# A change to a kernel

A Trainium2 kernel in Tile for eight cores. Each change is traced through the code before it is run; then its result is given, and at the end why.

## The inputs

From the reference program:

~~~python
kernel_name = 'mk_vit_tower_d1_tok_img1024_r4_2910c6'
~~~

The reference program's inputs, by name, type and shape, before any split over the cores:

~~~text
x: bfloat16 [32, 512, 256, 4]
L0_tok_weight: bfloat16 [256, 4]
L0_tok_weighted_sum: bfloat16 [256, 256]
L0_attn_Wq: bfloat16 [256, 256]
L0_attn_bq: bfloat16 [256]
L0_attn_Wk: bfloat16 [256, 256]
L0_attn_bk: bfloat16 [256]
L0_attn_Wv: bfloat16 [256, 256]
L0_attn_bv: bfloat16 [256]
L0_attn_Wo: bfloat16 [256, 256]
L0_attn_bo: bfloat16 [256]
L0_attn_Wpk: bfloat16 [256, 256]
L0_attn_bpk: bfloat16 [256]
L0_attn_Wpq: bfloat16 [256, 256]
L0_attn_bpq: bfloat16 [256]
L0_attn_rel_emb: bfloat16 [128, 256]
L0_attn_ln_g: bfloat16 [256]
L0_attn_ln_b: bfloat16 [256]
L0_ffn_router_w: bfloat16 [256, 8]
L0_ffn_router_b: bfloat16 [8]
L0_ffn_w1: bfloat16 [8, 256, 1024]
L0_ffn_b1: bfloat16 [8, 1024]
L0_ffn_w2: bfloat16 [8, 1024, 256]
L0_ffn_b2: bfloat16 [8, 256]
~~~

## The kernel

This version passes the check below.

~~~python
import math
import numpy as np
import ml_dtypes
import concourse.bass as bass
from concourse.kernels.custom_comms import mesh
from concourse import mybir
F32 = mybir.dt.float32
BF = mybir.dt.bfloat16
U32 = mybir.dt.uint32
ALU = mybir.AluOpType
ACTF = mybir.ActivationFunctionType
AX = mybir.AxisListType
NPBF = ml_dtypes.bfloat16
GROUP = [list(range(8))]
def input_shard_spec():
    return {
        "x": (("core_a", "core_b", "hbm"), None, None, None),
        "L0_ffn_w1": (("core_a", "core_b", "hbm"), None, None),
        "L0_ffn_b1": (("core_a", "core_b", "hbm"), None),
        "L0_ffn_w2": (("core_a", "core_b", "hbm"), None, None),
        "L0_ffn_b2": (("core_a", "core_b", "hbm"), None),
    }
def _bucket(r):
    a = abs(r)
    if a <= 32:
        b = r
    else:
        b = (math.ceil(math.log(a / 32) / math.log(127 / 32) * 31 - 1e-5) + 32) * (1 if r > 0 else -1)
    return min(127, max(0, b + 64))
def _consts():
    c = {}
    c["ident"] = np.eye(128)
    gx = np.zeros((128, 512))
    gy = np.zeros((128, 512))
    for w in range(512):
        gx[_bucket(255 - w), w] += 1
        gy[_bucket(w - 255), w] += 1
    gx[127] -= 1
    gy[127] -= 1
    c["gx"], c["gy"] = gx, gy
    e = np.zeros((128, 2))
    e[127, 0] = 1
    e[0, 1] = 1
    c["e2"] = e
    p = np.arange(128)
    c["rmask"] = (np.arange(8)[None, :] == 7 - (p // 16)[:, None])
    c["hmask"] = (np.arange(8)[None, :] == (p // 16)[:, None])
    sel = np.zeros((128, 4, 32))
    for q in range(128):
        j, b, r = q // 32, (q % 32) // 8, q % 8
        sel[q, b, 8 * j + r] = 1
    c["sel"] = sel.reshape(128, 128)
    c["mean"] = np.full((128, 128), 1 / 256)
    c["ones"] = np.ones((128, 128))
    c["ltri"] = (p[:, None] < p[None, :])
    c["iota"] = np.broadcast_to(np.arange(128), (128, 128))
    c["part"] = np.broadcast_to(p[:, None], (128, 4))
    return c
def rstd(nc, t):
    nc.scalar.activation(out=t[:], in_=t[:], func=ACTF.Ln)
    nc.scalar.activation(out=t[:], in_=t[:], func=ACTF.Exp, scale=-0.5)
class K:
    pass
def load_consts(tc, k, pool):
    nc = tc.nc
    for name, v in _consts().items():
        t = pool.tile([128, v.shape[1]], BF, name="c_" + name)
        d = nc.inline_tensor(np.ascontiguousarray(v.astype(NPBF)), name="const_" + name)
        nc.sync.dma_start(out=t[:], in_=d[:, :])
        setattr(k, name, t)
def load_weights(tc, k, ins, pool):
    nc = tc.nc
    for n in ("Wq", "Wk", "Wv", "Wo", "Wpk", "Wpq"):
        t = pool.tile([128, 2, 256], BF, name="w_" + n)
        nc.gpsimd.dma_start(out=t[:], in_=ins["L0_attn_" + n][:, :].rearrange("(a p) f -> p a f", p=128))
        setattr(k, n, t)
def setup_tables(tc, k, ins, keep):
    nc = tc.nc
    V = nc.vector
    with tc.sbuf_pool(name="tabs", bufs=1) as sp:
        pp = k.pp
        rel = sp.tile([128, 256], BF, name="rel")
        nc.scalar.dma_start(out=rel[:], in_=ins["L0_attn_rel_emb"][:, :])
        bc = {}
        for n in ("ln_g", "ln_b", "bpk", "bpq"):
            t = sp.tile([128, 256], BF, name="bc_" + n)
            nc.scalar.dma_start(out=t[:], in_=ins["L0_attn_" + n][:].partition_broadcast(128))
            bc[n] = t
        st = sp.tile([128, 6], F32, name="st")
        mv = sp.tile([128, 2], F32, name="mv")
        V.bn_stats(out=st[:], in_=rel[:])
        V.bn_aggr(out=mv[:], in_=st[:])
        rs = sp.tile([128, 1], F32, name="rs")
        V.tensor_scalar(out=rs[:], in0=mv[:, 1:2], scalar1=1e-5, scalar2=None, op0=ALU.add)
        rstd(nc, rs)
        re0 = sp.tile([128, 256], F32, name="re0")
        V.tensor_scalar(out=re0[:], in0=rel[:], scalar1=mv[:, 0:1], scalar2=rs[:], op0=ALU.subtract, op1=ALU.mult)
        V.tensor_tensor(out=re0[:], in0=re0[:], in1=bc["ln_g"][:], op=ALU.mult)
        re = sp.tile([128, 256], BF, name="re")
        V.tensor_tensor(out=re[:], in0=re0[:], in1=bc["ln_b"][:], op=ALU.add)
        pt = pp.tile([128, 4, 256], BF, name="pt")
        for a in range(2):
            nc.tensor.transpose(pt[:, 0, a * 128:(a + 1) * 128], re[:, a * 128:(a + 1) * 128], k.ident[:])
        reT = sp.tile([128, 256], BF, name="reT")
        V.tensor_copy(reT[:], pt[:, 0, :])
        P = {}
        for n in ("pk", "pq"):
            ps = pp.tile([128, 256], F32, name="ps_" + n, tag="sm")
            W = k.Wpk if n == "pk" else k.Wpq
            for a in range(2):
                nc.tensor.matmul(ps[:], reT[:, a * 128:(a + 1) * 128], W[:, a, :], start=(a == 0), stop=(a == 1))
            t = sp.tile([128, 256], BF, name="t_" + n)
            V.tensor_tensor(out=t[:], in0=ps[:], in1=bc["b" + n][:], op=ALU.add)
            P[n] = t
        k.tabX = nc.dram_tensor("tabX", [256, 512], BF)
        k.tabY = nc.dram_tensor("tabY", [256, 512], BF)
        dpk = sp.tile([128, 2], F32, name="dpk")
        for n, g, dram in (("pk", k.gx, k.tabX), ("pq", k.gy, k.tabY)):
            for a in range(2):
                ps = pp.tile([128, 512], F32, name="ps_tab", tag="sm")
                nc.tensor.matmul(ps[:], P[n][:, a * 128:(a + 1) * 128], g[:], start=True, stop=True)
                t = sp.tile([128, 512], BF, name="t_tab", bufs=2)
                nc.scalar.copy(t[:], ps[:])
                if n == "pk":
                    V.tensor_copy(dpk[:, a:a + 1], ps[:, 400:401])
                nc.sync.dma_start(out=dram[a * 128:(a + 1) * 128, :], in_=t[:])
        cols = sp.tile([128, 2, 3, 8], BF, name="cols")
        ps2 = pp.tile([128, 2, 2], F32, name="ps2", tag="sm")
        for a in range(2):
            nc.tensor.matmul(ps2[:, a, :], P["pq"][:, a * 128:(a + 1) * 128], k.e2[:], start=True, stop=True)
        pq2 = sp.tile([128, 2, 2], F32, name="pq2")
        V.tensor_copy(pq2[:], ps2[:])
        for a in range(2):
            V.tensor_scalar(out=cols[:, a, 0, :], in0=k.hmask[:], scalar1=dpk[:, a:a + 1], scalar2=None, op0=ALU.mult)
            for e in range(2):
                V.tensor_scalar(out=cols[:, a, 1 + e, :], in0=k.hmask[:], scalar1=pq2[:, a, e:e + 1], scalar2=None, op0=ALU.mult)
        k.WqE = keep.tile([128, 2, 16, 32], BF, name="WqE")
        k.WkE = keep.tile([128, 2, 16, 32], BF, name="WkE")
        nc.gpsimd.memset(k.WqE[:], 0.0)
        nc.gpsimd.memset(k.WkE[:], 0.0)
        pe = pp.tile([128, 2, 16, 3], F32, name="pe", tag="sm")
        for W, E, lo, hi in ((k.Wq, k.WqE, 0, 1), (k.Wk, k.WkE, 1, 3)):
            nm = "q" if lo == 0 else "k"
            for a in range(2):
                nc.gpsimd.tensor_copy(E[:, a, :, 0:16], W[:, a, :].rearrange("p (h d) -> p h d", d=16))
            wT = sp.tile([128, 2, 256], BF, name="wT" + nm)
            for a in range(2):
                for f in range(2):
                    nc.tensor.transpose(pt[:, 1 + f, a * 128:(a + 1) * 128], W[:, a, f * 128:(f + 1) * 128], k.ident[:])
            V.tensor_copy(wT[:], pt[:, 1:3, :])
            for a in range(2):
                for f in range(2):
                    for c in range(lo, hi):
                        nc.tensor.matmul(pe[:, a, 8 * f:8 * f + 8, c], wT[:, f, a * 128:(a + 1) * 128], cols[:, f, c, :], start=True, stop=True)
            for a in range(2):
                V.tensor_copy(E[:, a, :, 16 + lo:16 + hi], pe[:, a, :, lo:hi])
        bcol = sp.tile([128, 2, 2], BF, name="bcol")
        for i, n in enumerate(("bq", "bk")):
            nc.scalar.dma_start(out=bcol[:, i, :], in_=ins["L0_attn_" + n][:].rearrange("(a p) -> p a", p=128))
        pd = pp.tile([1, 3, 16], F32, name="pd", tag="sm")
        for c in range(3):
            for f in range(2):
                nc.tensor.matmul(pd[:, c, 8 * f:8 * f + 8], bcol[:, 0 if c == 0 else 1, f:f + 1], cols[:, f, c, :], start=True, stop=True)
        brow = sp.tile([1, 3, 16, 4, 32], F32, name="brow")
        V.memset(brow[:], 0.0)
        brb = sp.tile([1, 2, 256], BF, name="brb")
        for i, n in enumerate(("bq", "bk")):
            nc.scalar.dma_start(out=brb[:, i, :], in_=ins["L0_attn_" + n][:].partition_broadcast(1))
        for r in range(4):
            for v, i in ((0, 0), (1, 1), (2, 1)):
                V.tensor_copy(brow[:, v, :, r, 0:16], brb[:, i, :].rearrange("p (h d) -> p h d", d=16))
            V.tensor_copy(brow[:, 0, :, r, 16], pd[:, 0, :])
            V.memset(brow[:, 0, :, r, 17:19], 1.0)
            V.tensor_copy(brow[:, 1, :, r, 17], pd[:, 1, :])
            V.memset(brow[:, 2, :, r, 16:17], 1.0)
            V.tensor_copy(brow[:, 2, :, r, 18], pd[:, 2, :])
        one = sp.tile([1, 1], F32, name="one")
        V.memset(one[:], 1.0)
        pb = pp.tile([128, 48], F32, name="pb", tag="sm")
        for v in range(3):
            for h in range(16):
                nc.tensor.matmul(pb[:, v * 16 + h:v * 16 + h + 1], brow[:, v, h, :, :].rearrange("p a b -> p (a b)"), one[:], start=True, stop=True)
        k.bext = keep.tile([128, 48], F32, name="bext")
        V.tensor_copy(k.bext[:], pb[:])
        k.ksc = keep.tile([128, 2], F32, name="ksc")
        scd = np.ones((128, 2), np.float32)
        scd[np.arange(128) % 32 == 18, 0] = 0
        scd[np.arange(128) % 32 == 17, 1] = 0
        d = nc.inline_tensor(scd, name="const_ksc")
        nc.scalar.dma_start(out=k.ksc[:], in_=d[:, :])
        k.WoP = keep.tile([128, 16, 256], BF, name="WoP")
        nc.gpsimd.memset(k.WoP[:], 0.0)
        for b in range(4):
            nc.sync.dma_start(out=k.WoP[32 * b:32 * b + 16, :, :], in_=ins["L0_attn_Wo"][:, :].rearrange("(h d) o -> d h o", d=16))
        bvb = sp.tile([128, 2, 2], BF, name="bvb")
        nc.scalar.dma_start(out=bvb[:, 0, :], in_=ins["L0_attn_bv"][:].rearrange("(a p) -> p a", p=128))
        nc.scalar.dma_start(out=bvb[:, 1, :], in_=ins["L0_attn_bo"][:].rearrange("(a p) -> p a", p=128))
        po = pp.tile([128, 2], F32, name="po", tag="sm")
        for a in range(2):
            for f in range(2):
                nc.tensor.matmul(po[:, a:a + 1], k.Wo[:, f, a * 128:(a + 1) * 128], bvb[:, 0, f:f + 1], start=(f == 0), stop=(f == 1))
        k.bo2 = keep.tile([128, 2], F32, name="bo2")
        V.tensor_tensor(out=k.bo2[:], in0=po[:], in1=bvb[:, 1, :], op=ALU.add)
def tok_stage(tc, k, ins):
    nc = tc.nc
    V = nc.vector
    with tc.sbuf_pool(name="toks", bufs=1) as sp:
        pp = k.pp
        wsr = sp.tile([128, 2, 256], BF, name="wsr")
        nc.scalar.dma_start(out=wsr[:], in_=ins["L0_tok_weighted_sum"][:, :].rearrange("(a p) i -> p a i", p=128))
        wdb = sp.tile([128, 2, 4], BF, name="wdb")
        nc.scalar.dma_start(out=wdb[:], in_=ins["L0_tok_weight"][:, :].rearrange("(a p) d -> p a d", p=128))
        wd = sp.tile([128, 2, 4], F32, name="wd")
        V.tensor_copy(wd[:], wdb[:])
        wsT = sp.tile([128, 2, 256], BF, name="wsT")
        pw = pp.tile([128, 1024], BF, name="px", bufs=2)
        for a in range(2):
            for i in range(2):
                nc.tensor.transpose(pw[:, i * 256 + a * 128:i * 256 + (a + 1) * 128], wsr[:, a, i * 128:(i + 1) * 128], k.ident[:])
        V.tensor_copy(wsT[:], pw[:, 0:512].rearrange("p (i o) -> p i o", i=2))
        xs = []
        for c in range(4):
            xt = sp.tile([128, 4, 256, 4], BF, name="xt", bufs=2)
            eng = nc.sync if c % 2 == 0 else nc.scalar
            eng.dma_start(out=xt[:], in_=ins["x"][c, :, :, :].rearrange("(t p) i d -> p t i d", p=128))
            xs.append(xt)
        n = 0
        for c in range(4):
            xT = sp.tile([128, 2, 4, 512], BF, name="xT", bufs=2)
            for i in range(2):
                for d0 in range(0, 4, 2):
                    px = pp.tile([128, 1024], BF, name="px", bufs=2)
                    for d in (d0, d0 + 1):
                        for t in range(4):
                            o = (d - d0) * 512 + t * 128
                            nc.tensor.transpose(px[:, o:o + 128], xs[c][:, t, i * 128:(i + 1) * 128, d], k.ident[:])
                    dst = xT[:, i, d0:d0 + 2, :].rearrange("p d t -> p (d t)")
                    if n % 2 == 0:
                        V.tensor_copy(dst, px[:])
                    else:
                        nc.scalar.copy(dst, px[:])
                    n += 1
            cs = slice(c * 512, (c + 1) * 512)
            for a in range(2):
                for d in range(4):
                    ph = pp.tile([128, 512], F32, name="ph", bufs=2)
                    for i in range(2):
                        nc.tensor.matmul(ph[:], wsT[:, i, a * 128:(a + 1) * 128], xT[:, i, d, :], start=(i == 0), stop=(i == 1))
                    if d == 0:
                        nc.scalar.activation(out=k.hT[:, a, cs], in_=ph[:], func=ACTF.Copy, scale=wd[:, a, 0:1])
                    else:
                        V.scalar_tensor_tensor(out=k.hT[:, a, cs], in0=ph[:], scalar=wd[:, a, d:d + 1], in1=k.hT[:, a, cs], op0=ALU.mult, op1=ALU.add)
            hb = sp.tile([128, 2, 512], BF, name="hb", bufs=2)
            sq = sp.tile([128, 2, 512], BF, name="sq", bufs=2)
            pm = pp.tile([128, 512], F32, name="pm")
            p2 = pp.tile([128, 512], F32, name="p2", tag="p2")
            for a in range(2):
                nc.gpsimd.tensor_copy(hb[:, a, :], k.hT[:, a, cs])
                nc.scalar.activation(out=sq[:, a, :], in_=k.hT[:, a, cs], func=ACTF.Square)
            for a in range(2):
                nc.tensor.matmul(pm[:], k.mean[:], hb[:, a, :], start=(a == 0), stop=(a == 1))
                nc.tensor.matmul(p2[:], k.mean[:], sq[:, a, :], start=(a == 0), stop=(a == 1))
            ms = sp.tile([128, 512], F32, name="ms", bufs=2)
            m2 = sp.tile([128, 512], F32, name="m2", bufs=2)
            nc.scalar.copy(ms[:], pm[:])
            nc.scalar.activation(out=m2[:], in_=pm[:], func=ACTF.Square)
            V.scalar_tensor_tensor(out=m2[:], in0=p2[:], scalar=1e-5, in1=m2[:], op0=ALU.add, op1=ALU.subtract)
            rstd(nc, m2)
            for a in range(2):
                xc = sp.tile([128, 512], F32, name="xc", bufs=2)
                nc.gpsimd.tensor_tensor(out=xc[:], in0=k.hT[:, a, cs], in1=ms[:], op=ALU.subtract)
                V.tensor_tensor(out=k.xh[:, a, cs], in0=xc[:], in1=m2[:], op=ALU.mult)
            for t in range(4):
                pv = pp.tile([128, 256], F32, name="pv", tag="p2")
                for a in range(2):
                    nc.tensor.matmul(pv[:], k.xh[:, a, c * 512 + t * 128:c * 512 + (t + 1) * 128], k.Wv[:, a, :], start=(a == 0), stop=(a == 1))
                nc.scalar.copy(k.Va[:, c * 4 + t, :, 0:16], pv[:].rearrange("p (h d) -> p h d", d=16))
def attention(tc, k):
    nc = tc.nc
    V = nc.vector
    scale = 1.0 / math.sqrt(48.0)
    qd = [nc.dram_tensor(f"qd{h}", [32, 4, 512], BF) for h in range(16)]
    kd = [nc.dram_tensor(f"kd{h}", [32, 4, 512], BF) for h in range(16)]
    with tc.sbuf_pool(name="atts", bufs=1) as sp, tc.psum_pool(name="attp", bufs=1) as pp:
        qms = [sp.tile([128, 4, 512], BF, name=f"qm{i}") for i in range(3)]
        for t in qms:
            nc.gpsimd.memset(t[:], 0.0)
        def prep(h):
            st = K()
            pq = pp.tile([128, 512], F32, name="prep")
            for b in range(4):
                for a in range(2):
                    nc.tensor.matmul(pq[32 * b:32 * b + 32, :], k.WqE[:, a, h, :], k.xh[:, a, b * 512:(b + 1) * 512], start=(a == 0), stop=(a == 1))
            qs = sp.tile([128, 512], BF, name="qs", bufs=2)
            V.tensor_scalar(out=qs[:], in0=pq[:], scalar1=k.bext[:, h:h + 1], scalar2=None, op0=ALU.add)
            pk = pp.tile([128, 512], F32, name="prep")
            for b in range(4):
                for a in range(2):
                    nc.tensor.matmul(pk[32 * b:32 * b + 32, :], k.WkE[:, a, h, :], k.xh[:, a, b * 512:(b + 1) * 512], start=(a == 0), stop=(a == 1))
            st.KR = sp.tile([128, 512], BF, name="KR", bufs=3)
            st.KL = sp.tile([128, 256], BF, name="KL", bufs=3)
            V.tensor_scalar(out=st.KR[:], in0=pk[:], scalar1=k.ksc[:, 0:1], scalar2=k.bext[:, 16 + h:17 + h], op0=ALU.mult, op1=ALU.add)
            V.tensor_scalar(out=st.KL[:], in0=pk[:, 256:512], scalar1=k.ksc[:, 1:2], scalar2=k.bext[:, 32 + h:33 + h], op0=ALU.mult, op1=ALU.add)
            st.Qm = qms[h % 3]
            for b in range(4):
                nc.sync.dma_start(out=st.Qm[32 * b:32 * b + 32, b, :], in_=qs[32 * b:32 * b + 32, :])
            out = []
            for nm, src, dram in (("q", qs, qd[h]), ("k", st.KR, kd[h])):
                nc.sync.dma_start(out=dram[:, :, :].rearrange("r b t -> b r t"), in_=src[:])
                rep = sp.tile([128, 4, 512], BF, name="rep" + nm, bufs=2)
                a0 = dram[:, :, :]
                nc.sync.dma_start(out=rep[:].rearrange("p b t -> p (b t)"), in_=bass.AP(tensor=a0.tensor, offset=0, ap=[[0, 8], [2048, 16], [1, 2048]]))
                dg = sp.tile([128, 64, 4, 8], BF, name="dg" + nm, bufs=2)
                m = k.rmask[:]
                mb = bass.AP(tensor=m.tensor, offset=m.offset, ap=[list(m.ap[0]), [0, 64], [1, 8]])
                for b in range(4):
                    nc.gpsimd.tensor_tensor(out=dg[:, :, b, :], in0=rep[:, b, :].rearrange("p (g r) -> p g r", r=8), in1=mb, op=ALU.mult)
                out.append(dg)
            st.Qd, st.Kd = out
            st.WX = sp.tile([128, 504], BF, name="WX", bufs=2)
            st.WY = sp.tile([128, 448], BF, name="WY", bufs=2)
            for W, tab, n in ((st.WX, k.tabX, 504), (st.WY, k.tabY, 448)):
                a0 = tab[:, :]
                nc.sync.dma_start(out=W[:], in_=bass.AP(tensor=a0.tensor, offset=h * 16 * 512, ap=[[1, 8], [512, 16], [1, n]]))
            return st
        def win(t):
            kt = t // 4
            return max(0, 128 * kt - 128), min(512, 32 * t + 154)
        def ystage(st):
            st.Y = []
            for t in range(16):
                ws, we = win(t)
                w = we - ws
                py = pp.tile([128, 512], F32, name="py", bufs=2)
                for j in range(4):
                    g = 4 * t + j
                    i0 = ws - 8 * g + 248
                    nc.tensor.matmul(py[32 * j:32 * j + 32, 0:w], st.Kd[:, g, :, :].rearrange("p b r -> p (b r)"), st.WY[:, i0:i0 + w], start=True, stop=True)
                ys = sp.tile([128, w], BF, name=f"ys{t}", bufs=2)
                V.tensor_copy(ys[:], py[:, 0:w])
                st.Y.append(ys)
        def sblock(st, ps, kt, qt):
            L = qt < kt - 1
            band = abs(qt - kt) <= 1
            lhsT = st.KL[:, kt * 128 - 256:kt * 128 - 128] if L else st.KR[:, kt * 128:(kt + 1) * 128]
            ops = []
            if band:
                for gl in range(16):
                    o = 8 * (16 * qt + gl) - 128 * kt
                    ops.append((ps[:].rearrange("p (b q) -> p b q", b=4)[:, :, 8 * gl:8 * gl + 8], st.WX[:, 248 - o:376 - o], st.Qd[:, 16 * qt + gl, :, :]))
                for t in range(4 * kt, 4 * kt + 4):
                    ws, we = win(t)
                    lo, hi = max(ws, 128 * qt), min(we, 128 * qt + 128)
                    if hi <= lo:
                        continue
                    for b in range(4):
                        o0 = b * 128 + lo - 128 * qt
                        p0 = 32 * (t % 4)
                        ops.append((ps[p0:p0 + 32, o0:o0 + hi - lo], k.sel[:, 32 * b:32 * b + 32], st.Y[t][:, lo - ws:hi - ws]))
            nc.tensor.matmul(ps[:].rearrange("p (b q) -> p b q", b=4), lhsT, st.Qm[:, :, qt * 128:(qt + 1) * 128], start=True, stop=True)
            for n, (o, l, r) in enumerate(ops):
                nc.tensor.matmul(o, l, r, start=False, stop=True, skip_group_check=True)
        shuf = [16 + (i % 16) for i in range(32)]
        sts = {0: prep(0)}
        ystage(sts[0])
        sts[1] = prep(1)
        for h in range(16):
            st = sts.pop(h)
            cx = pp.tile([128, 512], F32, name="cx")
            for qt in range(4):
                for k0 in range(0, 4, 2):
                    ps = pp.tile([128, 1024], F32, name="ps", bufs=2)
                    for kk in range(2):
                        sblock(st, ps[:, 512 * kk:512 * kk + 512], k0 + kk, qt)
                    pr = sp.tile([128, 1024], BF, name="pr", bufs=4)
                    nc.scalar.activation(out=pr[:], in_=ps[:], func=ACTF.Exp, scale=scale)
                    for kk in range(2):
                        for b in range(4):
                            nc.tensor.matmul(cx[32 * b:32 * b + 32, qt * 128:(qt + 1) * 128], k.Va[:, b * 4 + k0 + kk, h, :], pr[:, kk * 512 + b * 128:kk * 512 + (b + 1) * 128],
                                             start=(k0 + kk == 0), stop=(k0 + kk == 3), skip_group_check=True)
                if qt == 0 and h + 1 < 16:
                    ystage(sts[h + 1])
                if qt == 1 and h + 2 < 16:
                    sts[h + 2] = prep(h + 2)
            sh = sp.tile([128, 512], F32, name="sh", bufs=2)
            V.stream_shuffle(out=sh[:], in_=cx[:], mask=shuf)
            V.reciprocal(out=sh[:], in_=sh[:])
            V.tensor_tensor(out=k.cn[:, h, :], in0=cx[:], in1=sh[:], op=ALU.mult)
def out_proj(tc, k):
    nc = tc.nc
    V = nc.vector
    with tc.psum_pool(name="wop", bufs=1) as pp:
        for a in range(2):
            pss = [pp.tile([128, 512], F32, name=f"wo{b}", bufs=2) for b in range(4)]
            for h in range(16):
                for b in range(4):
                    nc.tensor.matmul(pss[b][:], k.WoP[32 * b:32 * b + 32, h, a * 128:(a + 1) * 128], k.cn[32 * b:32 * b + 32, h, :], start=(h == 0), stop=(h == 15))
            for b in range(4):
                cs = slice(b * 512, (b + 1) * 512)
                V.scalar_tensor_tensor(out=k.hT[:, a, cs], in0=pss[b][:], scalar=k.bo2[:, a:a + 1], in1=k.hT[:, a, cs], op0=ALU.add, op1=ALU.add)
def front(tc, ins, k, keep):
    nc = tc.nc
    load_consts(tc, k, keep)
    load_weights(tc, k, ins, keep)
    k.hT = keep.tile([128, 2, 2048], F32, name="hT")
    with tc.sbuf_pool(name="mid", bufs=1) as mid:
        k.xh = mid.tile([128, 2, 2048], BF, name="xh")
        k.Va = mid.tile([128, 16, 16, 32], BF, name="Va")
        nc.gpsimd.memset(k.Va[:], 1.0)
        k.cn = mid.tile([128, 16, 512], BF, name="cn")
        with tc.psum_pool(name="pre", bufs=1) as k.pp:
            setup_tables(tc, k, ins, mid)
            tok_stage(tc, k, ins)
        attention(tc, k)
        out_proj(tc, k)
def load_ffn(tc, k, ins, keep):
    nc = tc.nc
    k.w1 = keep.tile([128, 2, 1024], BF, name="w1")
    nc.gpsimd.dma_start(out=k.w1[:], in_=ins["L0_ffn_w1"][0, :, :].rearrange("(a p) f -> p a f", p=128))
    k.w2 = keep.tile([128, 8, 256], BF, name="w2")
    nc.gpsimd.dma_start(out=k.w2[:], in_=ins["L0_ffn_w2"][0, :, :].rearrange("(a p) f -> p a f", p=128))
    b1 = keep.tile([128, 8], BF, name="b1b")
    nc.gpsimd.dma_start(out=b1[:], in_=ins["L0_ffn_b1"][0, :].rearrange("(a p) -> p a", p=128))
    k.b1 = keep.tile([128, 8], F32, name="b1")
    nc.gpsimd.tensor_copy(k.b1[:], b1[:])
    k.b2 = keep.tile([128, 256], BF, name="b2")
    nc.gpsimd.dma_start(out=k.b2[:], in_=ins["L0_ffn_b2"][0, :].partition_broadcast(128))
    k.rwb = keep.tile([128, 2, 8], BF, name="rwb")
    nc.gpsimd.dma_start(out=k.rwb[:], in_=ins["L0_ffn_router_w"][:, :].rearrange("(a p) e -> p a e", p=128))
    k.rb = keep.tile([128, 8], BF, name="rb")
    nc.gpsimd.dma_start(out=k.rb[:], in_=ins["L0_ffn_router_b"][:].partition_broadcast(128))
def post(tc, ins, outs, k):
    nc = tc.nc
    V = nc.vector
    hown = nc.dram_tensor("hown", [2048, 256], BF)
    hall = nc.dram_tensor("hall", [16384, 256], BF)
    out2 = outs[0][:, :, :].rearrange("b s d -> (b s) d")
    with tc.sbuf_pool(name="posts", bufs=1) as sp, tc.psum_pool(name="postp", bufs=1) as pp:
        hb = sp.tile([128, 2, 2048], BF, name="hb")
        sq = sp.tile([128, 2, 2048], BF, name="sq2")
        for a in range(2):
            nc.gpsimd.tensor_copy(hb[:, a, :], k.hT[:, a, :])
            nc.scalar.activation(out=sq[:, a, :], in_=k.hT[:, a, :], func=ACTF.Square)
        ht = sp.tile([128, 16, 256], BF, name="ht")
        for t in range(0, 16, 4):
            pt = pp.tile([128, 4, 256], BF, name="pt", bufs=2)
            for u in range(4):
                for a in range(2):
                    nc.tensor.transpose(pt[:, u, a * 128:(a + 1) * 128], hb[:, a, (t + u) * 128:(t + u + 1) * 128], k.ident[:])
            V.tensor_copy(ht[:, t:t + 4, :], pt[:])
        nc.sync.dma_start(out=hown[:, :].rearrange("(t p) d -> p t d", p=128), in_=ht[:])
        pS = pp.tile([128, 8], F32, name="pS", tag="sm")
        for a in range(2):
            nc.tensor.matmul(pS[:], k.mean[:], k.rwb[:, a, :], start=(a == 0), stop=(a == 1))
        rwc = sp.tile([128, 2, 9], F32, name="rwc")
        V.memset(rwc[:, :, 8:9], 1.0 / 256)
        for a in range(2):
            V.tensor_tensor(out=rwc[:, a, 0:8], in0=k.rwb[:, a, :], in1=pS[:], op=ALU.subtract)
        pl = pp.tile([128, 16, 10], F32, name="pl", tag="sm")
        for t in range(16):
            ts = slice(t * 128, (t + 1) * 128)
            for a in range(2):
                nc.tensor.matmul(pl[:, t, 0:9], k.hT[:, a, ts], rwc[:, a, :], start=(a == 0), stop=(a == 1))
            for a in range(2):
                nc.tensor.matmul(pl[:, t, 9:10], sq[:, a, ts], k.mean[:, 0:1], start=(a == 0), stop=(a == 1))
        lg = sp.tile([128, 16, 10], F32, name="lg")
        V.tensor_copy(lg[:], pl[:])
        rs = sp.tile([128, 16], F32, name="rs2")
        V.tensor_tensor(out=rs[:], in0=lg[:, :, 8], in1=lg[:, :, 8], op=ALU.mult)
        V.scalar_tensor_tensor(out=rs[:], in0=lg[:, :, 9], scalar=1e-5, in1=rs[:], op0=ALU.add, op1=ALU.subtract)
        rstd(nc, rs)
        def bc(ap, dims):
            return bass.AP(tensor=ap.tensor, offset=ap.offset, ap=[list(ap.ap[0])] + dims)
        z = sp.tile([128, 16, 8], F32, name="z")
        V.tensor_tensor(out=z[:], in0=lg[:, :, 0:8], in1=bc(rs[:], [[1, 16], [0, 8]]), op=ALU.mult)
        V.tensor_tensor(out=z[:], in0=z[:], in1=bc(k.rb[:], [[0, 16], [1, 8]]), op=ALU.add)
        mx = sp.tile([128, 16], F32, name="mx")
        V.tensor_reduce(out=mx[:], in_=z[:], axis=AX.X, op=ALU.max)
        V.tensor_tensor(out=z[:], in0=z[:], in1=bc(mx[:], [[1, 16], [0, 8]]), op=ALU.subtract)
        ez = sp.tile([128, 16, 8], F32, name="ez")
        nc.scalar.activation(out=ez[:], in_=z[:], func=ACTF.Exp)
        V.tensor_reduce(out=mx[:], in_=ez[:], axis=AX.X, op=ALU.add)
        V.reciprocal(out=mx[:], in_=mx[:])
        sc = sp.tile([128, 8, 16], F32, name="sc")
        V.tensor_tensor(out=sc[:].rearrange("p e t -> p t e"), in0=ez[:], in1=bc(mx[:], [[1, 16], [0, 8]]), op=ALU.mult)
        scx = sp.tile([128, 8, 16], F32, name="scx")
        mesh.tile_mesh_alltoall_device(tc, scx[:], sc[:], replica_groups=GROUP)
        mesh.tile_mesh_allgather_device(tc, hall[:, :], hown[:, :], replica_groups=GROUP)
        nc.scalar.dma_start(out=out2, in_=hall[:, :])
        s = scx[:].rearrange("p r t -> p (r t)")
        T = 7
        lo = sp.tile([128, 1], F32, name="lo")
        V.memset(lo[:], 0.0)
        thr = sp.tile([128, T], F32, name="thr")
        cnt = sp.tile([128, T], F32, name="cnt")
        cntb = sp.tile([128, T], BF, name="cntb")
        junk = sp.tile([128, 128], BF, name="junk")
        ns = sp.tile([128, 1], F32, name="ns")
        nj = sp.tile([128, T], F32, name="nj")
        step = 0.125
        for it in range(10):
            V.tensor_scalar(out=thr[:], in0=k.iota[:, 1:T + 1], scalar1=step, scalar2=lo[:], op0=ALU.mult, op1=ALU.add)
            for j in range(T):
                V.tensor_scalar(out=junk[:], in0=s, scalar1=thr[:, j:j + 1], scalar2=0.0, op0=ALU.is_ge, op1=ALU.add, accum_out=cnt[:, j:j + 1])
            V.tensor_copy(cntb[:], cnt[:])
            pc = pp.tile([128, T], F32, name="pc", tag="sm")
            nc.tensor.matmul(pc[:], k.ones[:], cntb[:], start=True, stop=True)
            V.tensor_scalar(out=nj[:], in0=pc[:], scalar1=511.5, scalar2=0.0, op0=ALU.is_ge, op1=ALU.add, accum_out=ns[:])
            V.scalar_tensor_tensor(out=lo[:], in0=ns[:], scalar=step, in1=lo[:], op0=ALU.mult, op1=ALU.add)
            step /= 8
        m = sp.tile([128, 128], F32, name="m")
        V.tensor_scalar(out=m[:], in0=s, scalar1=lo[:], scalar2=None, op0=ALU.is_ge)
        inc = sp.tile([128, 128], F32, name="inc")
        V.tensor_tensor_scan(out=inc[:], data0=k.ones[:], data1=m[:], initial=0.0, op0=ALU.mult, op1=ALU.add)
        rc = sp.tile([128, 1], BF, name="rc")
        V.tensor_copy(rc[:], inc[:, 127:128])
        pb = pp.tile([128, 1], F32, name="pbase", tag="sm")
        nc.tensor.matmul(pb[:], k.ltri[:], rc[:], start=True, stop=True)
        base = sp.tile([128, 1], F32, name="base")
        V.tensor_copy(base[:], pb[:])
        pos = sp.tile([128, 128], F32, name="pos")
        V.scalar_tensor_tensor(out=pos[:], in0=inc[:], scalar=base[:], in1=m[:], op0=ALU.add, op1=ALU.mult)
        V.tensor_scalar(out=pos[:], in0=pos[:], scalar1=-1.0, scalar2=None, op0=ALU.add)
        bq = sp.tile([128, 3, 128], F32, name="bq")
        for i in range(3):
            V.tensor_scalar(out=bq[:, i, :], in0=pos[:], scalar1=128.0 * (i + 1) - 0.5, scalar2=None, op0=ALU.is_ge)
        V.tensor_tensor(out=bq[:, 0, :], in0=bq[:, 0, :], in1=bq[:, 1, :], op=ALU.add)
        bqb = sp.tile([128, 128], BF, name="bqb")
        V.tensor_tensor(out=bqb[:], in0=bq[:, 0, :], in1=bq[:, 2, :], op=ALU.add)
        ab = sp.tile([128, 128], F32, name="ab")
        V.scalar_tensor_tensor(out=ab[:], in0=bqb[:], scalar=-128.0, in1=pos[:], op0=ALU.mult, op1=ALU.add)
        abb = sp.tile([128, 128], BF, name="abb")
        V.tensor_scalar(out=abb[:], in0=ab[:], scalar1=200.0, scalar2=None, op0=ALU.min)
        ohA = sp.tile([128, 128, 128], BF, name="ohA")
        V.tensor_tensor(out=ohA[:], in0=bc(k.iota[:], [[0, 128], [1, 128]]), in1=bc(abb[:], [[1, 128], [0, 128]]), op=ALU.is_equal)
        ohB = sp.tile([128, 128, 4], BF, name="ohB")
        V.tensor_tensor(out=ohB[:], in0=bc(k.iota[:], [[0, 128], [1, 4]]), in1=bc(bqb[:], [[1, 128], [0, 4]]), op=ALU.is_equal)
        g = [sp.tile([128, 128], BF, name=f"g{i}") for i in range(3)]
        r1 = sp.tile([128, 128], F32, name="r1")
        nc.gpsimd.tensor_copy(g[0][:], s)
        nc.gpsimd.tensor_tensor(out=r1[:], in0=s, in1=g[0][:], op=ALU.subtract)
        nc.gpsimd.tensor_copy(g[1][:], r1[:])
        nc.gpsimd.tensor_tensor(out=g[2][:], in0=r1[:], in1=g[1][:], op=ALU.subtract)
        R = sp.tile([128, 128, 5, 4], BF, name="R")
        for i, v in enumerate((bc(k.iota[:], [[1, 128], [0, 4]]), bc(k.part[:], [[0, 128], [1, 4]]), bc(g[0][:], [[1, 128], [0, 4]]), bc(g[1][:], [[1, 128], [0, 4]]), bc(g[2][:], [[1, 128], [0, 4]]))):
            V.tensor_tensor(out=R[:, :, i, :], in0=ohB[:], in1=v, op=ALU.mult)
        pg = pp.tile([128, 5, 4], F32, name="pg", tag="sm")
        for c in range(128):
            nc.tensor.matmul(pg[:].rearrange("p v b -> p (v b)"), ohA[:, c, :], R[:, c, :, :].rearrange("p v b -> p (v b)"), start=(c == 0), stop=(c == 127))
        sl = sp.tile([128, 5, 4], F32, name="sl")
        V.tensor_copy(sl[:], pg[:])
        idf = sp.tile([128, 4], F32, name="idf")
        V.scalar_tensor_tensor(out=idf[:], in0=sl[:, 0, :], scalar=128.0, in1=sl[:, 1, :], op0=ALU.mult, op1=ALU.add)
        pay = sp.tile([128, 1032], BF, name="pay")
        idu = pay[:, 1024:1032].bitcast(U32)
        V.tensor_copy(idu, idf[:])
        G = sp.tile([128, 4], F32, name="G")
        V.tensor_tensor(out=G[:], in0=sl[:, 3, :], in1=sl[:, 4, :], op=ALU.add)
        V.tensor_tensor(out=G[:], in0=G[:], in1=sl[:, 2, :], op=ALU.add)
        xT = sp.tile([128, 2, 512], BF, name="xT2")
        for j in range(4):
            xg = sp.tile([128, 256], BF, name="xg", bufs=4)
            nc.gpsimd.indirect_dma_start(out=xg[:], out_offset=None, in_=hall[:, :], in_offset=bass.IndirectOffsetOnAxis(ap=idu[:, j:j + 1], axis=0))
            st = sp.tile([128, 6], F32, name="st2", bufs=2)
            mv = sp.tile([128, 2], F32, name="mv2", bufs=2)
            V.bn_stats(out=st[:], in_=xg[:])
            V.bn_aggr(out=mv[:], in_=st[:])
            r = sp.tile([128, 1], F32, name="r2", bufs=2)
            V.tensor_scalar(out=r[:], in0=mv[:, 1:2], scalar1=1e-5, scalar2=None, op0=ALU.add)
            rstd(nc, r)
            xn = sp.tile([128, 256], BF, name="xn", bufs=2)
            V.tensor_scalar(out=xn[:], in0=xg[:], scalar1=mv[:, 0:1], scalar2=r[:], op0=ALU.subtract, op1=ALU.mult)
            px = pp.tile([128, 2, 128], BF, name="px", bufs=2)
            for a in range(2):
                nc.tensor.transpose(px[:, a, :], xn[:, a * 128:(a + 1) * 128], k.ident[:])
            V.tensor_copy(xT[:, :, j * 128:(j + 1) * 128], px[:])
        h1 = sp.tile([128, 8, 512], BF, name="h1")
        for f in range(8):
            ph = pp.tile([128, 512], F32, name="ph", bufs=2)
            for a in range(2):
                nc.tensor.matmul(ph[:], k.w1[:, a, f * 128:(f + 1) * 128], xT[:, a, :], start=(a == 0), stop=(a == 1))
            if f % 2 == 0:
                nc.scalar.activation(out=h1[:, f, :], in_=ph[:], func=ACTF.Relu, bias=k.b1[:, f:f + 1])
            else:
                V.tensor_scalar(out=h1[:, f, :], in0=ph[:], scalar1=k.b1[:, f:f + 1], scalar2=0.0, op0=ALU.add, op1=ALU.max)
        for j in range(4):
            po = pp.tile([128, 256], F32, name="po", tag="pt", bufs=2)
            for f in range(8):
                nc.tensor.matmul(po[:], h1[:, f, j * 128:(j + 1) * 128], k.w2[:, f, :], start=(f == 0), stop=(f == 7))
            eo = sp.tile([128, 256], F32, name="eo", bufs=2)
            V.tensor_tensor(out=eo[:], in0=po[:], in1=k.b2[:], op=ALU.add)
            V.tensor_scalar(out=pay[:, j * 256:(j + 1) * 256], in0=eo[:], scalar1=G[:, j:j + 1], scalar2=None, op0=ALU.mult)
        every = sp.tile([128, 8, 1032], BF, name="every")
        mesh.tile_mesh_allgather_device(tc, every[:], pay[:], "R P F -> S P R F", replica_groups=GROUP)
        for e in range(8):
            ide = every[:, e, 1024:1032].bitcast(U32)
            for j in range(4):
                nc.gpsimd.indirect_dma_start(out=out2, out_offset=bass.IndirectOffsetOnAxis(ap=ide[:, j:j + 1], axis=0), in_=every[:, e, j * 256:(j + 1) * 256], in_offset=None, compute_op=ALU.add)
def kernel(tc, ins, outs):
    with tc.sbuf_pool(name="keep", bufs=1) as keep:
        k = K()
        front(tc, ins, k, keep)
        load_ffn(tc, k, ins, keep)
        post(tc, ins, outs, k)
~~~

## The check

Each version is built for the chip and then run in the instruction-level simulator with its race detector on. The run must end, and the outputs must be finite and agree with the reference within bounds. A version can fail by a data race, a semaphore race, a deadlock, NaN or inf, wrong values, a read of memory that it has not written, or a refusal by the build. The simulator fills memory that was never written with NaN and refuses most reads of bytes that still belong to an earlier tile. Tile gives a tile its slot at its first write; tiles of one tag take their slots in the order in which the code first writes them, while other ready work may be reordered; a deadlock over slots is found when the kernel is built.

## Change 1, to the kernel above

~~~diff
--- before.py
+++ after.py
@@ -74,10 +74,10 @@
         t = pool.tile([128, 2, 256], BF, name="w_" + n)
         nc.gpsimd.dma_start(out=t[:], in_=ins["L0_attn_" + n][:, :].rearrange("(a p) f -> p a f", p=128))
         setattr(k, n, t)
-def setup_tables(tc, k, ins, keep):
+def setup_tables(tc, k, ins, keep, sp):
     nc = tc.nc
     V = nc.vector
-    with tc.sbuf_pool(name="tabs", bufs=1) as sp:
+    if True:
         pp = k.pp
         rel = sp.tile([128, 256], BF, name="rel")
         nc.scalar.dma_start(out=rel[:], in_=ins["L0_attn_rel_emb"][:, :])
@@ -113,7 +113,16 @@
             V.tensor_tensor(out=t[:], in0=ps[:], in1=bc["b" + n][:], op=ALU.add)
             P[n] = t
         k.tabX = nc.dram_tensor("tabX", [256, 512], BF)
-        k.tabY = nc.dram_tensor("tabY", [256, 512], BF)
+        k.tabY = nc.dram_tensor("tabY", [16, 32, 512], BF)
+        zr = sp.tile([128, 16, 136], BF, name="zr")
+        V.memset(zr[:].bitcast(U32), 0)
+        a0 = k.tabY[:, :, :]
+        for u in range(4):
+            nc.sync.dma_start(out=bass.AP(tensor=a0.tensor, offset=16 * 512 + 128 * u, ap=[[16384, 16], [512, 16], [1, 128]]), in_=zr[0:16, :, 0:128])
+        k.pds = [[nc.dram_tensor(f"pd{i}_{t}", [4, 128, 512], BF) for t in range(4)] for i in range(3)]
+        for i in range(3):
+            for t in range(4):
+                nc.sync.dma_start(out=k.pds[i][t][:, :, 377:512].rearrange("b k v -> k b v"), in_=zr[:, 0:4, 0:135])
         dpk = sp.tile([128, 2], F32, name="dpk")
         for n, g, dram in (("pk", k.gx, k.tabX), ("pq", k.gy, k.tabY)):
             for a in range(2):
@@ -123,7 +132,10 @@
                 nc.scalar.copy(t[:], ps[:])
                 if n == "pk":
                     V.tensor_copy(dpk[:, a:a + 1], ps[:, 400:401])
-                nc.sync.dma_start(out=dram[a * 128:(a + 1) * 128, :], in_=t[:])
+                if n == "pk":
+                    nc.sync.dma_start(out=dram[a * 128:(a + 1) * 128, :], in_=t[:])
+                else:
+                    nc.sync.dma_start(out=dram[8 * a:8 * a + 8, 0:16, :], in_=t[:])
         cols = sp.tile([128, 2, 3, 8], BF, name="cols")
         ps2 = pp.tile([128, 2, 2], F32, name="ps2", tag="sm")
         for a in range(2):
@@ -201,10 +213,10 @@
                 nc.tensor.matmul(po[:, a:a + 1], k.Wo[:, f, a * 128:(a + 1) * 128], bvb[:, 0, f:f + 1], start=(f == 0), stop=(f == 1))
         k.bo2 = keep.tile([128, 2], F32, name="bo2")
         V.tensor_tensor(out=k.bo2[:], in0=po[:], in1=bvb[:, 1, :], op=ALU.add)
-def tok_stage(tc, k, ins):
+def tok_stage(tc, k, ins, sp):
     nc = tc.nc
     V = nc.vector
-    with tc.sbuf_pool(name="toks", bufs=1) as sp:
+    if True:
         pp = k.pp
         wsr = sp.tile([128, 2, 256], BF, name="wsr")
         nc.scalar.dma_start(out=wsr[:], in_=ins["L0_tok_weighted_sum"][:, :].rearrange("(a p) i -> p a i", p=128))
@@ -218,12 +230,7 @@
             for i in range(2):
                 nc.tensor.transpose(pw[:, i * 256 + a * 128:i * 256 + (a + 1) * 128], wsr[:, a, i * 128:(i + 1) * 128], k.ident[:])
         V.tensor_copy(wsT[:], pw[:, 0:512].rearrange("p (i o) -> p i o", i=2))
-        xs = []
-        for c in range(4):
-            xt = sp.tile([128, 4, 256, 4], BF, name="xt", bufs=2)
-            eng = nc.sync if c % 2 == 0 else nc.scalar
-            eng.dma_start(out=xt[:], in_=ins["x"][c, :, :, :].rearrange("(t p) i d -> p t i d", p=128))
-            xs.append(xt)
+        xs = k.xs
         n = 0
         for c in range(4):
             xT = sp.tile([128, 2, 4, 512], BF, name="xT", bufs=2)
@@ -280,19 +287,34 @@
     V = nc.vector
     scale = 1.0 / math.sqrt(48.0)
     qd = [nc.dram_tensor(f"qd{h}", [32, 4, 512], BF) for h in range(16)]
-    kd = [nc.dram_tensor(f"kd{h}", [32, 4, 512], BF) for h in range(16)]
     with tc.sbuf_pool(name="atts", bufs=1) as sp, tc.psum_pool(name="attp", bufs=1) as pp:
-        qms = [sp.tile([128, 4, 512], BF, name=f"qm{i}") for i in range(3)]
-        for t in qms:
-            nc.gpsimd.memset(t[:], 0.0)
-        def prep(h):
+        def prep_q(h):
             st = K()
             pq = pp.tile([128, 512], F32, name="prep")
             for b in range(4):
                 for a in range(2):
                     nc.tensor.matmul(pq[32 * b:32 * b + 32, :], k.WqE[:, a, h, :], k.xh[:, a, b * 512:(b + 1) * 512], start=(a == 0), stop=(a == 1))
             qs = sp.tile([128, 512], BF, name="qs", bufs=2)
-            V.tensor_scalar(out=qs[:], in0=pq[:], scalar1=k.bext[:, h:h + 1], scalar2=None, op0=ALU.add)
+            nc.scalar.activation(out=qs[:], in_=pq[:], func=ACTF.Identity, bias=k.bext[:, h:h + 1])
+            dram = qd[h]
+            nc.sync.dma_start(out=dram[:, :, :].rearrange("r b t -> b r t"), in_=qs[:])
+            rep = sp.tile([128, 4, 512], BF, name="rep", bufs=2)
+            a0 = dram[:, :, :]
+            nc.sync.dma_start(out=rep[:].rearrange("p b t -> p (b t)"), in_=bass.AP(tensor=a0.tensor, offset=0, ap=[[0, 8], [2048, 16], [1, 2048]]))
+            st.Qm = k.qms[h % 3]
+            for b in range(4):
+                nc.sync.dma_start(out=st.Qm[32 * b:32 * b + 32, b, :], in_=qs[32 * b:32 * b + 32, :])
+            st.Qd = sp.tile([128, 64, 4, 8], BF, name="dgq", bufs=2)
+            m = k.rmask[:]
+            mb = bass.AP(tensor=m.tensor, offset=m.offset, ap=[list(m.ap[0]), [0, 64], [1, 8]])
+            for b in range(4):
+                nc.gpsimd.tensor_tensor(out=st.Qd[:, :, b, :], in0=rep[:, b, :].rearrange("p (g r) -> p g r", r=8), in1=mb, op=ALU.mult)
+            st.WX = sp.tile([128, 504], BF, name="WX", bufs=2)
+            a0 = k.tabX[:, :]
+            nc.sync.dma_start(out=st.WX[:], in_=bass.AP(tensor=a0.tensor, offset=h * 16 * 512, ap=[[1, 8], [512, 16], [1, 504]]))
+            return st
+        def prep_k(h, st):
+            st.h = h
             pk = pp.tile([128, 512], F32, name="prep")
             for b in range(4):
                 for a in range(2):
@@ -301,72 +323,50 @@
             st.KL = sp.tile([128, 256], BF, name="KL", bufs=3)
             V.tensor_scalar(out=st.KR[:], in0=pk[:], scalar1=k.ksc[:, 0:1], scalar2=k.bext[:, 16 + h:17 + h], op0=ALU.mult, op1=ALU.add)
             V.tensor_scalar(out=st.KL[:], in0=pk[:, 256:512], scalar1=k.ksc[:, 1:2], scalar2=k.bext[:, 32 + h:33 + h], op0=ALU.mult, op1=ALU.add)
-            st.Qm = qms[h % 3]
-            for b in range(4):
-                nc.sync.dma_start(out=st.Qm[32 * b:32 * b + 32, b, :], in_=qs[32 * b:32 * b + 32, :])
-            out = []
-            for nm, src, dram in (("q", qs, qd[h]), ("k", st.KR, kd[h])):
-                nc.sync.dma_start(out=dram[:, :, :].rearrange("r b t -> b r t"), in_=src[:])
-                rep = sp.tile([128, 4, 512], BF, name="rep" + nm, bufs=2)
-                a0 = dram[:, :, :]
-                nc.sync.dma_start(out=rep[:].rearrange("p b t -> p (b t)"), in_=bass.AP(tensor=a0.tensor, offset=0, ap=[[0, 8], [2048, 16], [1, 2048]]))
-                dg = sp.tile([128, 64, 4, 8], BF, name="dg" + nm, bufs=2)
-                m = k.rmask[:]
-                mb = bass.AP(tensor=m.tensor, offset=m.offset, ap=[list(m.ap[0]), [0, 64], [1, 8]])
-                for b in range(4):
-                    nc.gpsimd.tensor_tensor(out=dg[:, :, b, :], in0=rep[:, b, :].rearrange("p (g r) -> p g r", r=8), in1=mb, op=ALU.mult)
-                out.append(dg)
-            st.Qd, st.Kd = out
-            st.WX = sp.tile([128, 504], BF, name="WX", bufs=2)
-            st.WY = sp.tile([128, 448], BF, name="WY", bufs=2)
-            for W, tab, n in ((st.WX, k.tabX, 504), (st.WY, k.tabY, 448)):
-                a0 = tab[:, :]
-                nc.sync.dma_start(out=W[:], in_=bass.AP(tensor=a0.tensor, offset=h * 16 * 512, ap=[[1, 8], [512, 16], [1, n]]))
-            return st
-        def win(t):
-            kt = t // 4
-            return max(0, 128 * kt - 128), min(512, 32 * t + 154)
-        def ystage(st):
-            st.Y = []
-            for t in range(16):
-                ws, we = win(t)
-                w = we - ws
-                py = pp.tile([128, 512], F32, name="py", bufs=2)
-                for j in range(4):
-                    g = 4 * t + j
-                    i0 = ws - 8 * g + 248
-                    nc.tensor.matmul(py[32 * j:32 * j + 32, 0:w], st.Kd[:, g, :, :].rearrange("p b r -> p (b r)"), st.WY[:, i0:i0 + w], start=True, stop=True)
-                ys = sp.tile([128, w], BF, name=f"ys{t}", bufs=2)
-                V.tensor_copy(ys[:], py[:, 0:w])
-                st.Y.append(ys)
+            st.TY = sp.tile([128, 377], BF, name="TY", bufs=2)
+            a0 = k.tabY[:, :, :]
+            nc.sync.dma_start(out=st.TY[:], in_=bass.AP(tensor=a0.tensor, offset=h * 32 * 512, ap=[[0, 4], [512, 32], [1, 377]]))
+            st.Y = [None] * 4
+        def pstage(st, kt):
+            ysb = sp.tile([128, 4, 377], BF, name="ysb", bufs=3)
+            for bp in range(2):
+                py = pp.tile([128, 2, 512], F32, name="py")
+                for i in range(2):
+                    b = 2 * bp + i
+                    nc.tensor.matmul(py[:, i, 0:377], st.KR[32 * b:32 * b + 32, kt * 128:(kt + 1) * 128], st.TY[32 * b:32 * b + 32, :], start=True, stop=True)
+                V.tensor_copy(ysb[:, 2 * bp:2 * bp + 2, :], py[:, :, 0:377])
+            dram = k.pds[st.h % 3][kt]
+            nc.sync.dma_start(out=dram[:, :, 0:377].rearrange("b k v -> k b v"), in_=ysb[:])
+            j0, j1 = (128 if kt == 0 else 0), (256 if kt == 3 else 384)
+            Y = sp.tile([128, 4, j1 - j0], BF, name=f"Y{kt}", bufs=2)
+            a0 = dram[:, :, :]
+            nc.sync.dma_start(out=Y[:], in_=bass.AP(tensor=a0.tensor, offset=127 + j0, ap=[[511, 128], [65536, 4], [1, j1 - j0]]))
+            st.Y[kt] = (Y, j0)
         def sblock(st, ps, kt, qt):
             L = qt < kt - 1
             band = abs(qt - kt) <= 1
             lhsT = st.KL[:, kt * 128 - 256:kt * 128 - 128] if L else st.KR[:, kt * 128:(kt + 1) * 128]
-            ops = []
+            pv = ps[:].rearrange("p (b q) -> p b q", b=4)
+            nc.tensor.matmul(pv, lhsT, st.Qm[:, :, qt * 128:(qt + 1) * 128], start=True, stop=True)
             if band:
                 for gl in range(16):
                     o = 8 * (16 * qt + gl) - 128 * kt
-                    ops.append((ps[:].rearrange("p (b q) -> p b q", b=4)[:, :, 8 * gl:8 * gl + 8], st.WX[:, 248 - o:376 - o], st.Qd[:, 16 * qt + gl, :, :]))
-                for t in range(4 * kt, 4 * kt + 4):
-                    ws, we = win(t)
-                    lo, hi = max(ws, 128 * qt), min(we, 128 * qt + 128)
-                    if hi <= lo:
-                        continue
-                    for b in range(4):
-                        o0 = b * 128 + lo - 128 * qt
-                        p0 = 32 * (t % 4)
-                        ops.append((ps[p0:p0 + 32, o0:o0 + hi - lo], k.sel[:, 32 * b:32 * b + 32], st.Y[t][:, lo - ws:hi - ws]))
-            nc.tensor.matmul(ps[:].rearrange("p (b q) -> p b q", b=4), lhsT, st.Qm[:, :, qt * 128:(qt + 1) * 128], start=True, stop=True)
-            for n, (o, l, r) in enumerate(ops):
-                nc.tensor.matmul(o, l, r, start=False, stop=True, skip_group_check=True)
+                    nc.tensor.matmul(pv[:, :, 8 * gl:8 * gl + 8], st.WX[:, 248 - o:376 - o], st.Qd[:, 16 * qt + gl, :, :], start=False, stop=True, skip_group_check=True)
+                Y, j0 = st.Y[kt]
+                c = 128 * (qt - kt + 1) - j0
+                nc.tensor.matmul(pv, k.ident[:], Y[:, :, c:c + 128], start=False, stop=True, skip_group_check=True)
         shuf = [16 + (i % 16) for i in range(32)]
-        sts = {0: prep(0)}
-        ystage(sts[0])
-        sts[1] = prep(1)
+        sts = {}
+        for h in range(2):
+            sts[h] = prep_q(h)
+            prep_k(h, sts[h])
+            if h == 0:
+                for kt in range(4):
+                    pstage(sts[0], kt)
         for h in range(16):
             st = sts.pop(h)
             cx = pp.tile([128, 512], F32, name="cx")
+            unit = 0
             for qt in range(4):
                 for k0 in range(0, 4, 2):
                     ps = pp.tile([128, 1024], F32, name="ps", bufs=2)
@@ -378,14 +378,18 @@
                         for b in range(4):
                             nc.tensor.matmul(cx[32 * b:32 * b + 32, qt * 128:(qt + 1) * 128], k.Va[:, b * 4 + k0 + kk, h, :], pr[:, kk * 512 + b * 128:kk * 512 + (b + 1) * 128],
                                              start=(k0 + kk == 0), stop=(k0 + kk == 3), skip_group_check=True)
-                if qt == 0 and h + 1 < 16:
-                    ystage(sts[h + 1])
-                if qt == 1 and h + 2 < 16:
-                    sts[h + 2] = prep(h + 2)
+                    if unit < 4 and h + 1 < 16:
+                        pstage(sts[h + 1], unit)
+                    if unit == 4 and h + 2 < 16:
+                        sts[h + 2] = prep_q(h + 2)
+                    if unit == 5 and h + 2 < 16:
+                        prep_k(h + 2, sts[h + 2])
+                    unit += 1
             sh = sp.tile([128, 512], F32, name="sh", bufs=2)
             V.stream_shuffle(out=sh[:], in_=cx[:], mask=shuf)
-            V.reciprocal(out=sh[:], in_=sh[:])
-            V.tensor_tensor(out=k.cn[:, h, :], in0=cx[:], in1=sh[:], op=ALU.mult)
+            rc = sp.tile([128, 512], F32, name="rcp", bufs=2)
+            nc.gpsimd.tensor_tensor(out=rc[:], in0=k.onef[:], in1=sh[:], op=ALU.divide)
+            V.tensor_tensor(out=k.cn[:, h, :], in0=cx[:], in1=rc[:], op=ALU.mult)
 def out_proj(tc, k):
     nc = tc.nc
     V = nc.vector
@@ -400,17 +404,28 @@
                 V.scalar_tensor_tensor(out=k.hT[:, a, cs], in0=pss[b][:], scalar=k.bo2[:, a:a + 1], in1=k.hT[:, a, cs], op0=ALU.add, op1=ALU.add)
 def front(tc, ins, k, keep):
     nc = tc.nc
-    load_consts(tc, k, keep)
-    load_weights(tc, k, ins, keep)
     k.hT = keep.tile([128, 2, 2048], F32, name="hT")
     with tc.sbuf_pool(name="mid", bufs=1) as mid:
         k.xh = mid.tile([128, 2, 2048], BF, name="xh")
         k.Va = mid.tile([128, 16, 16, 32], BF, name="Va")
-        nc.gpsimd.memset(k.Va[:], 1.0)
         k.cn = mid.tile([128, 16, 512], BF, name="cn")
-        with tc.psum_pool(name="pre", bufs=1) as k.pp:
-            setup_tables(tc, k, ins, mid)
-            tok_stage(tc, k, ins)
+        k.qms = [mid.tile([128, 4, 512], BF, name=f"qm{i}") for i in range(3)]
+        k.onef = mid.tile([128, 512], F32, name="onef")
+        with tc.sbuf_pool(name="pres", bufs=1) as sp, tc.psum_pool(name="pre", bufs=1) as k.pp:
+            xs = []
+            for c in range(4):
+                xt = sp.tile([128, 4, 256, 4], BF, name="xt", bufs=4)
+                nc.sync.dma_start(out=xt[:], in_=ins["x"][c, :, :, :].rearrange("(t p) i d -> p t i d", p=128))
+                xs.append(xt)
+            k.xs = xs
+            load_consts(tc, k, keep)
+            load_weights(tc, k, ins, keep)
+            setup_tables(tc, k, ins, mid, sp)
+            for t in k.qms:
+                nc.gpsimd.memset(t[:], 0.0)
+            nc.gpsimd.memset(k.Va[:], 1.0)
+            nc.gpsimd.memset(k.onef[:], 1.0)
+            tok_stage(tc, k, ins, sp)
         attention(tc, k)
         out_proj(tc, k)
 def load_ffn(tc, k, ins, keep):
~~~

### Trace

1. The diff, in order.
- `setup_tables` and `tok_stage` lose pools `tabs` and `toks` and share one `sp` (pool `pres`).
- `tabY` becomes [16, 32, 512] with rows 16..31 zeroed from `zr`. Twelve DRAM tensors `pds` get zero tails at 377..511.
- The `pq` table is stored at `dram[8a:8a+8, 0:16, :]`.
- `xt` moves to `front` with `bufs=4`, on the sync queue.
- `kd`, `Kd`, `WY` and `ystage` go. `prep` splits into `prep_q` (the `qs` bias now on ScalarE) and `prep_k` (loads `TY`). `pstage` makes `py` [128, 2, 512], `ysb`, a DRAM round trip and `Y{kt}`.
- `sblock` adds Y by one identity matmul.
- The schedule goes by `unit`. The reciprocal becomes a GpSimd divide of `onef` by `sh`. `qms` and `onef` live in `mid`.

2. Is every byte of `tabY` written before `TY` reads it? The zero DMA has offset 16·512 + 128u, steps 16384 and 512, and run 128. For u=0..3 that fills rows 16..31 and columns 0..511 of all 16 heads. Table stores for a=0,1 fill heads 0..7 and 8..15, rows 0..15. `zr` has 136 bf16 columns, so its U32 view has 68, and the memset covers all of it. `TY` partition 32b+r reads `tabY[h, r, 0:377]`. It closes: all bytes are written, and KR rows 16..31, which are finite, meet zeros.

3. Does the skewed read give the old index? The old path: partition 16·rr+d of WY holds `tabY[d, rr+col]`. The mask selects rr=7−r, and the column starts at ws−8g+248, so key 8g+r meets column 255+q−k. The new path: `Y` reads flat 127+j0+511k+(j−j0), which in row k is v=127+j−k, with j=q_local+128(qt−kt+1). That is v=255+q−k with q and k counted in the whole sequence. For kt=0, j0=128 and c is 0 or 128 in width 256. For kt=1, c is 0, 128 or 256 in width 384. For kt=3, c is 0 or 128 in width 256. All slices fit.

4. Are the ends of the skew inside the tensor, and is the cut at 377 right? The smallest v is 127+0−127=0. The largest is 127+383−0=510, inside the 512 row. The flat maximum in a plane is 511·127+510=65407, below 65536. Columns 0..376 come from `ysb` and 377..511 from `zr`, 135 wide, so nothing unwritten is read. At v=377 the distance is 122: log(122/32)/log(127/32)·31≈30.1, ceiling 31, bucket 63+64=127, whose table column is zero by `gy[127] -= 1`. At 121 it is about 29.9, bucket 126, nonzero and kept. The cut is exact.

5. PSUM in attention: `prep` 1 bank, `py` 2, `ps` 2×2=4, `cx` 1, which makes 8. In `pstage` the row tiles b=2bp and 2bp+1 run with K=32. The PSUM page of the Trainium skill states that different row tiles must not write one bank at once. Here i=0 and i=1 address `py[:, i, ...]`, separate 2 KiB banks, and the next `bp` reuses the slot only after `V.tensor_copy` has read it. Each output of 377 fp32 is 1508 bytes, inside a bank. No collision follows.

6. Accumulation in `sblock`: the full matmul with `start=True` comes first and covers all 512 columns; the WX matmuls and the identity matmul then add with `start=False`. No other group opens in that bank before them, and matmuls run in issue order on that engine. It holds.

7. Could rotating slots wait in a circle? `prep_q(h+2)` at unit 4 writes `WX` and `dgq` with `bufs=2`, the slots of head h, still read in units 5 and 7. Those PE reads need nothing of head h+2, so the writes simply wait. GpSimd's divide for head h follows once PE finishes head h, whether or not the `dgq` multiplies precede it; `cx` of h+1 then waits only for the VectorE multiply into `k.cn` that follows the divide. `KR` and `KL` have three slots: head h+2 reuses h−1. `Y{kt}` has two: head h+1 reuses h−1, finished. `qms[h%3]` behaves likewise. No cycle appears.

8. DRAM reuse: `pds[h % 3][kt]` is rewritten three heads later. The write, the skewed read and the tail zeroing all name the same tensors inside Tile's tracked DMAs, so RAW and WAR become waits. `qd` has one tensor per head.

9. Operand legality: `qs` is ScalarE reading PSUM and writing SBUF, with an SBUF bias. The GpSimd divide reads `onef` and `sh`, both SBUF and fp32; `onef` is memset in `front`. `sh` holds softmax sums, since `Va` columns 16..31 stay 1.0, so it is positive. Whether GpSimd takes `ALU.divide` the Trainium skill does not say; no line shows a refusal. `py` is read over two banks by one copy, as `ps` is by Exp.

10. Space in the front phase, bytes per partition with 32-byte padding. `keep`: constants 3712, weights 6144, `hT` 16384, together 26240; the later `load_ffn` tiles add 8832. `mid`: 8192+16384+16384+12288+2048+4096+192+32+8192+32=67840. `pres`: `xt` 32768; table tiles 40032 (`brow` 24576, `zr` 4352 among them); token tiles 38976 (`xT` 16384, five pairs of 4096, the rest 2112); total 111776.

11. Does that fit 208 KiB = 212992? Without `load_ffn`: 26240+67840+111776=205856, which leaves 7136. With those tiles counted at the same time: 214688, which is 1696 over. `load_ffn` is written after `pres` and `mid` close, and a tile gets its slot at its first write, so these tiles need no slot while `pres` is live. Whether the builder reserves a pool's full size from its opening is not printed; this stays the open point.

12. Tags in the merged pool: `st`, `mv`, `rs`, `rel`, `wTq`, `wTk` against `wsr`, `wdb`, `wd`, `wsT`, `xT`, `hb`, `sq`, `ms`, `m2`, `xc` do not collide. `xt` has four tiles for four slots. `qms` and `Va` are memset before any read.

13. Weighing: indices, banks, slots and written bytes all close. The riskiest new access is the 511-step read of `pds`, closed by the 377-wide store together with the 135-wide zero tail. The remaining risk is a build refusal over space, should later `keep` tiles be charged during `pres`, or over the GpSimd divide. The forecast is that the version passes.

Verdict before the run: it passes the check (chance of passing: 69 in 100).

### Result

The version was refused by the build.

~~~text
AssertionError: tensor_tensor on nc.gpsimd: divide with in0 dt.float32, in1 dt.float32 and out dt.float32 has no Pool-engine datapath: with a floating-point out the Pool engine runs only pow, or add, subtract and mult on floating-point inputs (neuron-cc: NCC_IBIR766 "the Pool engine only supports pow/add/subtract/mult for float TensorTensor", or NCC_IXCG966 / NCC_IXCG083 when in0 is a 32- or 64-bit integer); use nc.vector.tensor_tensor
~~~

## Trying a fix

The message refuses a `tensor_tensor` on `nc.gpsimd` with `divide` and float32 for in0, in1 and out. The only such line is `nc.gpsimd.tensor_tensor(out=rc[:], in0=k.onef[:], in1=sh[:], op=ALU.divide)`, which change 1 put in place of `V.reciprocal`. Steps 9 and 13 left this operation open and forecast a pass. `onef`, `sh` and `rc` are all F32, so the float rule applies: pow, add, subtract or mult only. A repair has to supply 1/sh by an allowed operation. Since 1/sh is sh to the power -1, `sh` as in0 and `onef` filled with -1.0 as in1 do that. A reciprocal on VectorE would also serve, but would undo the move to GpSimd. The other printed `nc.gpsimd.tensor_tensor` lines use mult or subtract.

~~~diff
--- before.py
+++ after.py
@@ -389,5 +389,5 @@
             V.stream_shuffle(out=sh[:], in_=cx[:], mask=shuf)
             rc = sp.tile([128, 512], F32, name="rcp", bufs=2)
-            nc.gpsimd.tensor_tensor(out=rc[:], in0=k.onef[:], in1=sh[:], op=ALU.divide)
+            nc.gpsimd.tensor_tensor(out=rc[:], in0=sh[:], in1=k.onef[:], op=ALU.pow)
             V.tensor_tensor(out=k.cn[:, h, :], in0=cx[:], in1=rc[:], op=ALU.mult)
 def out_proj(tc, k):
@@ -425,5 +425,5 @@
                 nc.gpsimd.memset(t[:], 0.0)
             nc.gpsimd.memset(k.Va[:], 1.0)
-            nc.gpsimd.memset(k.onef[:], 1.0)
+            nc.gpsimd.memset(k.onef[:], -1.0)
             tok_stage(tc, k, ins, sp)
         attention(tc, k)
~~~

The message names pow as allowed for floats, and `sh` holds positive softmax sums, so the power -1 is finite and equals the reciprocal. `onef` has no other reader. Tiles, slots and waits are unchanged. New risk lies in the operand order or accuracy of pow. The refusal stopped the build inside head 0, so a fault later in the build or in the run, such as space in `pres`, may still be hidden; steps 2 to 8 weigh against one. Chance of passing: 77 in 100.

The patched version was refused by the build.

~~~text
ValueError: Not enough space for pool "pres" with 109.15625 kb per partition, max_allocated=0 in MemoryType.SB. There was 107.34375 kb per partition left
Pool allocated at kernel.py:414
~~~

### A second try, on top of the first

The run shows the divide fault gone; a space fault that it hid now shows. Pool `pres` needs 109.15625 kb, the 111776 bytes of step 10, and 107.34375 kb or 109920 bytes were left. It is thus 1856 bytes over, likely because `keep` is charged in full at its opening, with the 8832 bytes of `load_ffn`; step 11 left that point open. Merging `tabs` and `toks` makes their tiles add up, and the new `zr` of [128, 16, 136] BF takes 4352. Only the zero fill from 16 partitions needs all sixteen of its rows. A repair has to free 1856 bytes. With [128, 4, 136], `zr` takes 1088 and frees 3264, with the merged pool and each `bufs` kept. The fill then uses all 128 partitions: 16 heads times 8 row pairs, eight runs of 128.

~~~diff
--- before.py
+++ after.py
@@ -115,9 +115,9 @@
         k.tabX = nc.dram_tensor("tabX", [256, 512], BF)
         k.tabY = nc.dram_tensor("tabY", [16, 32, 512], BF)
-        zr = sp.tile([128, 16, 136], BF, name="zr")
+        zr = sp.tile([128, 4, 136], BF, name="zr")
         V.memset(zr[:].bitcast(U32), 0)
         a0 = k.tabY[:, :, :]
-        for u in range(4):
-            nc.sync.dma_start(out=bass.AP(tensor=a0.tensor, offset=16 * 512 + 128 * u, ap=[[16384, 16], [512, 16], [1, 128]]), in_=zr[0:16, :, 0:128])
+        for u in range(8):
+            nc.sync.dma_start(out=bass.AP(tensor=a0.tensor, offset=16 * 512 + 128 * u, ap=[[16384, 16], [1024, 8], [1, 128]]), in_=zr[:, 0, 0:128])
         k.pds = [[nc.dram_tensor(f"pd{i}_{t}", [4, 128, 512], BF) for t in range(4)] for i in range(3)]
         for i in range(3):
~~~

`pres` falls to 108512 bytes against 109920 left, 1408 to spare. The eight fills cover elements 8192 to 16383 of each head once, which is rows 16..31, and the tails still read `zr[:, 0:4, 0:135]` inside the tile. Pool `atts` needs about 72600 bytes and fits. The fill pairs [128, 128] with [16, 8, 128], as the `WX` load pairs its shapes. The rest of the risk is pow's value in the simulator and a fault seen only in the run. Chance of passing: 82 in 100.

The patched version passed the check.

The run confirms that the build takes pow on GpSimd and `pres` at its smaller size, and that outputs stay within bounds; it was not run on a chip. The patch cures both faults for the check. It keeps the inversion on GpSimd, the merged pool and every `bufs`, and gives up only the four-DMA zero fill, now eight. Shrinking `onef`, 2048 bytes, was another place to find the space, untested.

## Why change 1 failed

Two rules decide. The first comes from the build's own message: which operations the Pool engine runs when the output is floating-point. Before the change the inversion was `V.reciprocal` on VectorE, so that limit never arose.

The second is that a pool is charged its full size when it opens, against what the open pools hold, tiles written later included. The sums bear this out. `keep` with the `load_ffn` tiles takes 35072 bytes and `mid` 67840, together 102912. From step 11's 212992 that leaves 110080, within 160 bytes of what the builder reported. Without the `load_ffn` tiles 118912 would have been left, and `pres` would have fitted. The first write decides a tile's slot, not the size of its pool.

Before the change `tabs` closed before `toks` opened, so their tiles never added up, only two `xt` were live at once, and `zr`, `onef` and the `qms` of `mid` were not there.

On a chip. The build refuses this version, so no program exists and nothing reaches a chip.

The trace in hindsight. Step 9 reached the failing instruction and let it go with "no line shows a refusal". It checked memory space, dtype and the sign of `sh`, but let the operation itself pass for lack of a rule. The printed code gave a warning: the diff moved the inversion from `V.reciprocal` to GpSimd with a new operation, while the kernel's other GpSimd `tensor_tensor` calls use only mult and subtract. The exact limit had to be known from the builder's rules.

Step 11 computed the larger total, 214688, and left open whether a pool is reserved in full from its opening. The second message settles that: it is, and the limit was 160 bytes tighter than step 11 took it. The patched version saves 3264 bytes, which brings the total to 211424.

Step 13 named both risks, space first and then the divide, and still forecast a pass. Both were real faults, and the divide hid the space because it stopped the build first.

To carry over. When a change moves an elementwise operation to a float `tensor_tensor` on GpSimd, check the ALU operation against what Pool's float `tensor_tensor` runs (pow, add, subtract, mult), apart from the memory and dtype checks. An operation that no other GpSimd line of the kernel uses needs its own support. When a change merges or enlarges pools, add up the full size of every pool open at once, tiles written later included; a total over the limit is a fault, not an open point.
